# A change to a kernel

A Trainium2 kernel in raw Bass. Each change is traced through the code before it is run; then its result is given, and at the end why.

## The inputs

The reference program's inputs, by name, type and shape:

~~~text
x: float32 [16, 256, 512]
ctx_2048: float32 [16, 256, 512]
mask_Bx1x2048_fk1: float32 [16, 1, 512]
L0_attn_w_q: float32 [512, 2048]
L0_attn_w_kv: float32 [512, 1024]
L0_attn_w_dense: float32 [2048, 512]
L0_xattn_Wq: float32 [256, 256]
L0_xattn_bq: float32 [256]
L0_xattn_Wk: float32 [256, 256]
L0_xattn_bk: float32 [256]
L0_xattn_Wv: float32 [256, 256]
L0_xattn_bv: float32 [256]
L0_ffn_Wg: float32 [8, 512]
L0_ffn_W1: float32 [8, 256, 512]
L0_ffn_W2: float32 [8, 512, 256]
L0_ffn_W3: float32 [8, 256, 512]
L0_ffn_bias: float32 [8]
~~~

## The kernel

This version passes the check below. Parts that the changes do not touch are left out, as marked.

~~~python
from contextlib import ExitStack
import concourse.bass as bass
from concourse import mybir
F32 = mybir.dt.float32
F32R = mybir.dt.float32r
BF16 = mybir.dt.bfloat16
I32 = mybir.dt.int32
ACT = mybir.ActivationFunctionType
ALU = mybir.AluOpType
AX = mybir.AxisListType
P = 128
BANK = 512
# ... lines 13 to 18 left out
def attention_phase(nc, x_rows, w_q, w_kv, w_dense, x1_rows, TOKENS, HIDDEN, SEQ, HEADS, GROUPS):
    D = P
    HALVES = 2
    G = GROUPS // HALVES
    HPG = HEADS // GROUPS
    NH = G * HPG
    TB = BANK // P
    KT = HIDDEN // P
# ... lines 27 to 34 left out
    with ExitStack() as ctx:
        def sb(name, shape, dt=F32):
            return ctx.enter_context(nc.sbuf_tensor(name, shape, dt))
        def psum(name, shape):
            return ctx.enter_context(nc.psum_tensor(name, shape, F32))
        def sem(name):
            return ctx.enter_context(nc.semaphore("a_" + name))
# ... lines 42 to 51 left out
        xn = sb("xn", [P, TB, HIDDEN])
        xT = [sb(f"xT_{s}", [P, KT, BANK], F32R) for s in "hl"]
# ... lines 54 to 59 left out
        ident = sb("ident", [P, P])
# ... lines 61 to 72 left out
        ps_c = psum("ps_c", [P, BANK])
        ps_d = psum("ps_d", [P, BANK])
        consts = sem("consts")
# ... lines 76 to 145 left out
        with nc.Block() as block:
# ... lines 147 to 149 left out
                def load_weights(half, which):
                    for n in which:
                        _high, _low, raw, src = chunks(half)[n]
                        sp.dma_start(raw, src).then_inc(w_loaded[n], 16)
# ... lines 154 to 223 left out
                def exponentials(t, u):
                    s = u % 2
                    act.wait_ge(max_done, UNITS * t + u + 1)
                    nc.scalar.activation(probs[:, s, 0:P], ps_s[s][:, 0:P], ACT.Exp, bias=negmax[:, s, 0:1],
                                         accum_out=rowsum[:, s, 0:1])
                    nc.scalar.activation(probs[:, s, P:3 * P], ps_s[s][:, P:3 * P], ACT.Exp,
                                         bias=negmax[:, s, 1:2], accum_out=rowsum[:, s, 1:2]).then_inc(exp_done, 1)
# ... lines 231 to 234 left out
                def weights_high(half, n):
                    high, _low, raw, _src = chunks(half)[n]
                    act.wait_ge(w_loaded[n], 16 * (half + 1))
                    nc.scalar.activation(high, raw, ACT.Copy).then_inc(w_high, 1)
# ... lines 239 to 285 left out
            def _(dve):
                def low(dst, ps, h):
                    return nc.vector.tensor_tensor(dst, ps, h.bitcast(F32), ALU.subtract)
                def row_stats(t, n):
                    if n == 0:
                        dve.wait_ge(x_loaded, 16 * (t + 1))
                    nc.vector.bn_stats(stats[:, n, :], x_in[:, n, :]).then_inc(stats_done, 1)
# ... lines 293 to 346 left out
                def weights_low(half, n):
                    high, low_part, raw, _src = chunks(half)[n]
                    dve.wait_ge(w_high, half * NCH + n + 1)
                    nc.vector.tensor_tensor(low_part, raw, high.bitcast(F32), ALU.subtract).then_inc(w_low, 1)
# ... lines 351 to 478 left out
                def transposes(t, u):
                    s = u % 2
                    pe.wait_ge(probs_done_first, UNITS * t + u + 1)
                    pe.wait_ge(probs_done, UNITS * t + u + 1)
                    for j in range(3):
                        ins = nc.tensor.transpose(ps_pT[s][:, j * P:(j + 1) * P], probs[:, s, j * P:(j + 1) * P], ident[:])
                    ins.then_inc(pT_filled, 1)
# ... lines 486 to 559 left out
def cross_attention_phase(nc, x1_seq, context_seq, mask, mask_cols, w_qT, b_q, w_kT, b_k, w_vT, b_v, aux_dram, rinv_dram, x2_seq):
    B, C, T = x1_seq.shape
# ... lines 562 to 577 left out
    with ExitStack() as ctx:
        def sb(name, shape, dt=F32):
            return ctx.enter_context(nc.sbuf_tensor("b_" + name, shape, dt))
        def psum(name, shape):
            return ctx.enter_context(nc.psum_tensor("b_" + name, shape, F32))
        def sem(name):
            return ctx.enter_context(nc.semaphore("b_" + name))
# ... lines 585 to 590 left out
        bias = {n: sb(f"bias_{n}", [P, 2]) for n in "qk"}
# ... lines 592 to 594 left out
        xn = sb("xn", [P, CT, T])
        xs = [sb(f"x_{s}", [P, CT, T], F32R) for s in "hl"]
        cs = [sb(f"c_{s}", [P, CT, T], F32R) for s in "hl"]
        raw = {n: sb(f"raw_{n}", [P, 2, T]) for n in "qk"}
# ... lines 599 to 610 left out
        ident = sb("ident", [P, P])
# ... lines 612 to 625 left out
        consts = sem("consts")
# ... lines 627 to 675 left out
        TILES = ["k0", "k1", "q0", "q1"]
# ... lines 677 to 699 left out
        def tile_no(b, name):
# ... lines 701 to 709 left out
        SCORES = {"prologue": [("M", q, k, p) for q in (2, 3) for k in range(TBL) for p in range(2)],
# ... lines 711 to 719 left out
        SLOTS = {k: slots(k) for k in SCORES}
# ... lines 721 to 723 left out
        def user_before(where, before, fill):
            i = SCORES[where].index(fill)
            mine = SLOTS[where][i]
# ... lines 727 to 748 left out
        with nc.Block() as block:
# ... lines 750 to 900 left out
            def _(pool):
# ... lines 902 to 939 left out
                def rows(seq, b, j):
# ... lines 941 to 1007 left out
            def _(act):
# ... lines 1009 to 1022 left out
                def normalised(b):
# ... lines 1024 to 1026 left out
                    for k in range(CT):
                        nc.scalar.activation(xn[:, k, :], x_in[:, k, :], ACT.Identity, bias=shift[:, k:k + 1],
                                             scale=rstd[:, k:k + 1]).then_inc(xn_done, 1)
# ... lines 1030 to 1090 left out
            def _(dve):
                dve.wait_ge(w_loaded, 16 * 20)
                for n, name in enumerate("qk"):
                    dve.wait_ge(w_high, n + 1)
                    for k in range(CT):
                        for p in range(2):
                            cols = (slice(None), k, slice(p * P, (p + 1) * P))
                            ins = nc.vector.tensor_tensor(
# ... lines 1099 to 1159 left out
                def split_maxima(g):
                    highs, lows = (nm_split[:, :, :, s, :].rearrange("t k i p -> t k p i") for s in range(2))
# ... lines 1162 to 1165 left out
                def reciprocal(g):
                    dve.wait_ge(sums_loaded, 16 * (g + 1))
                    nc.vector.reciprocal(rsum[:], sums[:]).then_inc(r_step, 1)
                    dve.wait_ge(r_step, g + 1)
# ... lines 1170 to 1209 left out
            def _(pe):
# ... lines 1211 to 1264 left out
                def max_scores(where, before, b, q, k, p):
# ... lines 1266 to 1269 left out
                    for i in range(2):
                        rows = slice(SIDE * i, SIDE * i + MAXROWS)
# ... lines 1272 to 1274 left out
                def exp_scores(where, before, b, q, k, p):
# ... lines 1276 to 1278 left out
                    for i in range(2):
                        rows = slice(SIDE * i, SIDE * i + EXPROWS)
# ... lines 1281 to 1335 left out
def in_steps(eng, steps, step, first=2, last=2):
# ... lines 1337 to 1350 left out
def experts_scratch(nc):
    E, T, H = 8, 4096, 512
    return [nc.dram_tensor("rows_by_expert", [E * (T + P) + P, H + 4], F32, kind="Internal").ap()]
def experts_phase(nc, out, w_gT, w_13T, w_2T, bias, rows):
    GT, H = BANK, out.shape[1]
    GROUPS = (out.shape[0] - P) // GT
    x2_rows = out[0:GROUPS * GT].rearrange("(g n) h -> g n h", n=GT)
    T = GROUPS * GT
    E = w_gT.shape[1]
    FF = w_2T.shape[1]
    TB = GT // P
    KT = H // P
    FT = FF // P
    assert GT == BANK and 2 * FF == BANK and H == BANK and E == GROUPS
    REGION = T + P
    PAD_ROW = E * REGION
    W0, W1, BEST, TOKEN, ROW = H, H + 1, H + 2, H + 3, H + 4
    TILES = 2 * T // P + E - 1
    PASSES = ((0, 0), (0, 1), (1, 0))
    with ExitStack() as ctx:
        def sb(name, shape, dt=F32):
            return ctx.enter_context(nc.sbuf_tensor("c_" + name, shape, dt))
        def early(tensors, place_of):
            with ExitStack() as at_first:
# ... lines 1375 to 1384 stand in the diff
        w2_loaded = ctx.enter_context(nc.semaphore("c_w2_loaded"))
        ident = sb("ident", [P, P])
        tile_expert = sb("tile_expert", [P, TILES])
# ... lines 1388 to 1406 stand in the diff
            return ctx.enter_context(nc.sbuf_tensor("r_" + name, shape, dt))
        def psum(name, shape):
# ... lines 1409 to 1415 stand in the diff
        minus_half = sb("minus_half", [P, TB])
        stats = sb("stats", [P, GROUPS, TB, 6])
        mv = sb("mv", [P, GROUPS, TB, 2])
        rstd = sb("rstd", [P, GROUPS, TB])
        shift = sb("shift", [P, GROUPS, TB])
# ... lines 1421 to 1452 stand in the diff
        n_tiles = sb("n_tiles", [P, E])
        first_tile = sb("first_tile", [P, E + 1])
        more_rows = sb("more_rows", [P, E, STEPS])
        tile_row = sb("tile_row", [P, TILES])
        tile_first = sb("tile_first", [P, TILES])
        tile_used = sb("tile_used", [P, TILES])
        tile_opens = sb("tile_opens", [P, TILES])
# ... lines 1460 to 1467 stand in the diff
        wg_high = sem("wg_high")
        wg_low = sem("wg_low")
        x2_loaded = [sem(f"x2_loaded{i}") for i in range(6)]
        w13_loaded = sem("w13_loaded")
        w13_high = sem("w13_high")
# ... lines 1473 to 1480 left out
        xT_low = sem("xT_low")
        logits_out = sem("logits_out")
        logits_copied = sem("logits_copied")
        logits_done = sem("logits_done")
        ez_done = sem("ez_done")
        route = sem("route")
        chosen_done = sem("chosen_done")
        counted = sem("counted")
        placed = sem("placed")
        scattered = [sem(f"scattered{i}") for i in range(6)]
        pads_placed = sem("pads_placed")
        padded = [sem(f"padded{i}") for i in range(2)]
        pad_tile_out = sem("pad_tile_out")
        spare_cleared = sem("spare_cleared")
        table = sem("table")
# ... lines 1496 to 1504 stand in the diff
            @block.sync
            def _(sp):
                def load(G):
                    sp.dma_start(group_rows(G)[:, :, 0:H], x2_rows[G].rearrange("(n p) h -> p n h", p=P)).then_inc(x2_loaded[SLOTS[G]], 16)
                load(0)
                sp.dma_start(wg_raw[:], w_gT.rearrange("(k p) e -> p k e", p=P)).then_inc(small_loaded, 16)
# ... lines 1511 to 1522 stand in the diff
                for e in range(0, E, 2):
                    r = sp.value_load(pad_row_int[0:1, e:e + 1], min_val=e * REGION, max_val=e * REGION + T)
                    sp.dma_start(rows[bass.ds(r, P), :], pad_rows[:]).then_inc(padded[0], 16)
                sp.wait_ge(pad_tile_out, 16)
                sp.wait_ge(spare_cleared, 16)
                sp.wait_ge(padded[0], 16 * E // 2)
# ... lines 1529 to 1534 stand in the diff
                nc.gpsimd.memset(minus_half[:], -0.5).then_inc(consts, 1)
                nc.gpsimd.memset(ones_bf[:], 1.0).then_inc(consts, 1)
                nc.gpsimd.memset(before_bf[:], 1.0).then_inc(consts, 1)
# ... lines 1538 to 1546 stand in the diff
                    pool.wait_ge(aggr_done, TB * (G + 1))
                    nc.gpsimd.tensor_scalar(rstd[:, G], mv[:, G, :, 1], LN_EPS, None, ALU.add).then_inc(norm_step, 1)
                    pool.wait_ge(norm_step, 3 * G + 1)
                    nc.gpsimd.tensor_tensor(rstd[:, G], rstd[:, G], minus_half[:], ALU.pow).then_inc(norm_step, 1)
                    pool.wait_ge(norm_step, 3 * G + 2)
                    nc.gpsimd.tensor_tensor(shift[:, G], mv[:, G, :, 0], rstd[:, G], ALU.mult).then_inc(norm_step, 1)
# ... lines 1553 to 1564 stand in the diff
                                        pattern=[[1, P]], channel_multiplier=-1).then_inc(consts, 1)
                nc.gpsimd.affine_select(out=lower[:], in_=lower[:], compare_op=ALU.is_gt, fill=0.0, base=0,
# ... lines 1567 to 1591 stand in the diff
                        nc.scalar.activation(group_rows(G)[:, n, 0:H], group_rows(G)[:, n, 0:H], ACT.Identity,
                                             bias=shift[:, G, n:n + 1], scale=rstd[:, G, n:n + 1]).then_inc(xn_done, 1)
                def highs(G):
                    if G >= 2:
                        act.wait_ge(logits_out, G - 1)
# ... lines 1597 to 1626 stand in the diff
                    act.dma_start(rows[bass.ds(r, P), :], pad_rows[:]).then_inc(padded[1], 16)
            @block.vector
            def _(dve):
                steps = [0]
                v = nc.vector
                def then(ins):
                    steps[0] += 1
                    ins.then_inc(route, 1)
                    dve.wait_ge(route, steps[0])
                def row_stats(G):
                    dve.wait_ge(x2_loaded[SLOTS[G]], 16 * uses(G))
                    for n in range(TB):
                        v.bn_stats(stats[:, G, n, :], group_rows(G)[:, n, 0:H]).then_inc(stats_done, 1)
                    dve.wait_ge(stats_done, TB * (G + 1))
                    for n in range(TB):
                        v.bn_aggr(mv[:, G, n, :], stats[:, G, n, :]).then_inc(aggr_done, 1)
                def lows(G):
                    for j in range(KT):
# ... lines 1645 to 1716 stand in the diff
                                     times_128[:, None, :].to_broadcast([P, E, STEPS]), ALU.is_gt))
                v.memset(first_tile[:, 0:1], 0.0)
                then(v.tensor_reduce(n_tiles[:], more_rows[:], AX.X, ALU.add))
                for e in range(E):
                    then(v.tensor_tensor(first_tile[:, e + 1:e + 2], first_tile[:, e:e + 1], n_tiles[:, e:e + 1], ALU.add))
                then(v.tensor_tensor(started[:], tile_no[:, :, None].to_broadcast([P, TILES, E - 1]),
                                     first_tile[:, None, 1:E].to_broadcast([P, TILES, E - 1]), ALU.is_ge))
                then(v.tensor_reduce(tile_expert[:], started[:], AX.X, ALU.add))
# ... lines 1725 to 1729 left out
                then(v.tensor_tensor(tile_opens[:], tile_first[:], tile_used[:], ALU.mult))
                then(v.tensor_scalar(tile_opens[:], tile_opens[:], 0.0, None, ALU.is_equal))
                for i in range(2):
                    then(v.tensor_scalar(sent[:, i, :], halves[:, 1 - i:1 - i + TILES], -16.0, None, ALU.add))
                    then(v.tensor_tensor(sent[:, i, :], sent[:, i, :], tile_opens[:], ALU.mult))
                    then(v.tensor_scalar(sent_before[:, i, :], sent[:, i, :], 16.0, None, ALU.add))
                then(v.tensor_scalar(tile_row[:], tile_expert[:], float(REGION), -float(PAD_ROW), ALU.mult, ALU.add))
# ... lines 1737 to 1747 stand in the diff
                        ins.then_inc(xT_filled, 1)
                def logits(G):
                    pe.wait_ge(xT_low, KT * (G + 1))
                    for j in range(KT):
                        for m, (a, c) in enumerate(PASSES):
                            ins = nc.tensor.matmul(ps_rT[:], wg[a][:, j, :], xT[G % 2][c][:, j, :],
# ... lines 1754 to 1790 stand in the diff
        def sb(name, shape, dt=F32):
            return ctx.enter_context(nc.sbuf_tensor("e_" + name, shape, dt))
        def psum(name, shape):
            return ctx.enter_context(nc.psum_tensor("e_" + name, shape, F32))
        def sem(name):
            return ctx.enter_context(nc.semaphore("e_" + name))
        row = [sb(f"row{i}", [P, ROW]) for i in range(2)]
        xT = [sb(f"xT_{s}", [P, 2, KT, P], F32R) for s in "hl"]
# ... lines 1799 to 1806 left out
        weight = [sb(f"weight{i}", [P, 1]) for i in range(2)]
        place = [sb(f"place{i}", [P, 1]) for i in range(2)]
        place_int = [sb(f"place_int{i}", [P, 1], I32) for i in range(2)]
# ... lines 1810 to 1812 left out
        ps_y = [psum(f"ps_y{i}", [P, H]) for i in range(2)]
# ... lines 1814 to 1817 left out
        h_filled = sem("h_filled")
        gate_done = sem("gate_done")
# ... lines 1820 to 1826 stand in the diff
        y_copied = sem("y_copied")
        y_out = [sem(f"y_out{i}") for i in range(2)]
# ... lines 1829 to 1831 left out
        with nc.Block() as block:
            @block.sync
            def _(sp):
                def tile(u, t, i):
# ... lines 1836 to 1839 left out
                    sp.dma_start(row[i][:], rows[bass.ds(r, P), :]).then_inc(row_loaded[i], 16)
                in_steps(sp, TILES, tile, last=1)
            @block.gpsimd
            def _(pool):
                def add_to_tokens(u, i):
# ... lines 1845 to 1848 left out
                    nc.gpsimd.indirect_dma_start(out, bass.IndirectOffsetOnAxis(place_int[i][:], 0), y[i][:], None,
                                                 compute_op=ALU.add).then_inc(y_out[i], 16)
# ... lines 1851 to 1853 left out
                for n in range(2):
                    nc.gpsimd.dma_start(tag[n][:], ident[:, 0:1]).then_inc(y_out[n], 16)
# ... lines 1856 to 1860 left out
            def _(act):
                def high(u, i):
                    act.wait_ge(x_transposed, u + 1)
                    nc.scalar.activation(xT[0][:, i], ps_x[i][:], ACT.Copy).then_inc(x_high, 1)
                def gT_copy(u):
                    act.wait_ge(g_transposed, u + 1)
                    nc.scalar.activation(gT[:], ps_g[:], ACT.Copy).then_inc(gT_done, 1)
                def tile(u, t, i):
                    if not isinstance(u, int) or u:
                        gT_copy(u - 1)
                    if not isinstance(u, int) or u < TILES - 1:
                        high(u + 1, 1 - i)
                    act.wait_ge(h_filled, u + 1)
# ... lines 1874 to 1885 stand in the diff
            def _(dve):
                S = 3
                def low(u, i):
                    dve.wait_ge(x_high, u + 1)
                    nc.vector.tensor_tensor(xT[1][:, i], ps_x[i][:], xT[0][:, i].bitcast(F32), ALU.subtract).then_inc(x_low, 1)
                def meta(u, t, i):
                    expert = tile_expert[:, u:u + 1] if isinstance(u, int) else tile_expert[:, bass.ds(u, 1)]
                    v = nc.vector
                    dve.wait_ge(row_loaded[i], 16 * (t + 1))
                    v.tensor_tensor(is_best[:], row[i][:, BEST:BEST + 1], expert, ALU.is_equal).then_inc(which, 1)
                    v.tensor_tensor(not_best[:], row[i][:, BEST:BEST + 1], expert, ALU.not_equal).then_inc(which, 1)
                    dve.wait_ge(which, S * u + 2)
                    v.tensor_tensor(best_weight[:], row[i][:, W0:W0 + 1], is_best[:], ALU.mult).then_inc(which, 1)
                    v.tensor_copy(place[i][:], row[i][:, TOKEN:TOKEN + 1])
                    dve.wait_ge(which, S * u + 3)
                    v.scalar_tensor_tensor(weight[i][:], row[i][:, W1:W1 + 1], not_best[:], best_weight[:],
                                           ALU.mult, ALU.add).then_inc(meta_done, 1)
                def y_copy(u, t, i):
                    if not isinstance(u, int) or u >= 2:
                        dve.wait_ge(y_out[i], 16 * t + 16)
                    nc.vector.tensor_copy(place_int[i][:], place[i][:]).then_inc(place_done, 1)
                    dve.wait_ge(y_filled, u + 1)
                    nc.vector.tensor_copy(y[i][:], ps_y[i][:]).then_inc(y_copied, 1)
                def tile(u, t, i):
# ... lines 1910 to 1915 left out
                    nc.vector.scalar_tensor_tensor(g[:], ps_h[i][:, FF:], weight[i][:], gate[:], ALU.mult,
                                                   ALU.mult).then_inc(g_done, 1)
# ... lines 1918 to 1923 left out
                def weights_low(e):
                    dve.wait_ge(w13_high, e - SPLIT_FIRST + 1)
                    nc.vector.tensor_tensor(w13[1][:, e], w13[1][:, e].bitcast(F32), w13[0][:, e].bitcast(F32),
                                            ALU.subtract).then_inc(w13_low, 1)
# ... lines 1928 to 1934 left out
                def transposes(u, t, i):
                    pe.wait_ge(row_loaded[i], 16 * (t + 1))
                    for j in range(KT):
                        ins = nc.tensor.transpose(ps_x[i][:, j, :], row[i][:, j * P:(j + 1) * P], ident[:])
                    ins.then_inc(x_transposed, 1)
# ... lines 1940 to 1990 left out
def decoder_layer(nc, x, context, mask, mask_cols, a_wq, a_wkv, a_wd, x_wq, x_bq, x_wk, x_bk, x_wv, x_bv,
                  f_wg, f_w13, f_w2, f_bias, out):
    B, S, H = x.shape
    GROUPS = 4
# ... lines 1995 to 2004 left out
def kernel(**inputs):
# ... lines 2006 to 2009 left out
    B, S, H = a["x"].shape
    C = a["L0_xattn_Wq"].shape[0]
# ... lines 2012 to 2040 left out
~~~

## The check

Each version is built for the chip and then run in the instruction-level simulator with its race detector on. The run must end, and the outputs must be finite and agree with the reference within bounds. A version can fail by a data race, a semaphore race, a deadlock, NaN or inf, wrong values, a read of memory that it has not written, or a refusal by the build. The simulator fills memory that was never written with NaN and refuses most reads of bytes that still belong to an earlier tile.

## Change 1, to the kernel above

~~~diff
--- before.py
+++ after.py
@@ -1375,10 +1375,10 @@
                 early_ones = [at_first.enter_context(nc.sbuf_tensor("c_" + name, shape, dt)) for name, shape, dt in tensors]
             return *early_ones, sb(*place_of)
         w13_high = sb("w13_h", [P, E, KT, 2 * FF], F32R)
-        SPLIT_FIRST = E // 2
+        RAW_FIRST, SPLIT_FIRST = E // 2, 2
         w13_raw, xn_b, above, equal, logits_T, started, w13_low = early([
-            ("w13_raw", [P, SPLIT_FIRST, KT, 2 * FF], F32), ("xn_b", [P, 2 * TB, ROW], F32), ("above", [P, 2 * TB, E, E], F32),
-            ("equal", [P, 2 * TB, E, E], F32), ("logits_T", [E, GT], F32), ("started", [P, TILES, E - 1], F32)], ("w13_l", [P, E, KT, 2 * FF], F32R))
+            ("w13_raw", [P, RAW_FIRST, KT, 2 * FF], F32), ("xn_b", [P, 2 * TB, ROW], F32), ("above", [P, TB, E, E], F32),
+            ("equal", [P, TB, E, E], F32), ("logits_T", [E, GT], F32), ("started", [P, TILES, E - 1], F32)], ("w13_l", [P, E, KT, 2 * FF], F32R))
         w13 = [w13_high, w13_low]
         *xT_parts, w2 = early([(f"xT{i}_{s}", [P, KT, GT], F32R) for i in range(2) for s in "hl"], ("w2", [P, E, FT, H]))
         xT = [xT_parts[0:2], xT_parts[2:4]]
@@ -1388,19 +1388,16 @@
         tile_expert_int = sb("tile_expert_int", [P, TILES], I32)
         tile_row_int = sb("tile_row_int", [P, TILES], I32)
         sent_before = sb("sent_before", [P, 2, TILES], I32)
-        route_tokens(nc, x2_rows, out, w_gT, w_13T, w_2T, bias, rows, w13, w13_raw, SPLIT_FIRST, xn_b, above, equal, logits_T, started, xT, w2,
+        route_tokens(nc, x2_rows, out, w_gT, w_13T, w_2T, bias, rows, w13, w13_raw, RAW_FIRST, SPLIT_FIRST, xn_b, above, equal, logits_T, started, xT, w2,
                      w2_loaded, ident, tile_expert, tile_expert_int, tile_row_int, sent_before,
                      GROUPS, GT, TB, KT, FT, T, H, E, REGION, PAD_ROW, W0, W1, BEST, TOKEN, ROW, TILES, PASSES)
-        run_experts(nc, rows, out, w_13T, w13, SPLIT_FIRST, w2, w2_loaded, ident, tile_expert, tile_expert_int, tile_row_int, sent_before,
+        run_experts(nc, rows, out, w_13T, w13, RAW_FIRST, SPLIT_FIRST, w2, w2_loaded, ident, tile_expert, tile_expert_int, tile_row_int, sent_before,
                     KT, FT, FF, H, E, W0, W1, BEST, TOKEN, ROW, TILES, PASSES)
-def route_tokens(nc, x2_rows, out, w_gT, w_13T, w_2T, bias, rows, w13, w13_raw, SPLIT_FIRST, xn_b, above, equal, logits_T, started, xT, w2, w2_loaded,
+def route_tokens(nc, x2_rows, out, w_gT, w_13T, w_2T, bias, rows, w13, w13_raw, RAW_FIRST, SPLIT_FIRST, xn_b, above, equal, logits_T, started, xT, w2, w2_loaded,
                  ident, tile_expert, tile_expert_int, tile_row_int, sent_before,
                  GROUPS, GT, TB, KT, FT, T, H, E, REGION, PAD_ROW, W0, W1, BEST, TOKEN, ROW, TILES, PASSES):
-    BATCHES = [(0,), (1, 2), (3, 4), (5, 6), (7,)]
     SLOTS = {0: 5, 1: 0, 2: 1, 3: 2, 4: 3, 5: 4, 6: 5, 7: 0}
-    LAST_OF = {batch[-1]: b for b, batch in enumerate(BATCHES)}
-    BB = 2 * TB
-    STATS_AHEAD, APPLY_AHEAD = 3, 2
+    STATS_AT = {2: 6, 3: 7}
     assert GROUPS == 8
     with ExitStack() as ctx:
         def sb(name, shape, dt=F32):
@@ -1409,7 +1406,7 @@
             return ctx.enter_context(nc.psum_tensor("r_" + name, shape, F32))
         def sem(name):
             return ctx.enter_context(nc.semaphore("r_" + name))
-        xn = [sb("xn_a", [P, BB, ROW]), xn_b, sb("xn_c", [P, BB, ROW])]
+        xn = [sb("xn_a", [P, 2 * TB, ROW]), xn_b, sb("xn_c", [P, 2 * TB, ROW])]
         wg_raw = sb("wg_raw", [P, KT, E])
         wg = [sb(f"wg_{s}", [P, KT, E], F32R) for s in "hl"]
         bias_b = sb("bias_b", [P, E])
@@ -1421,32 +1418,32 @@
         STEPS = T // P
         HALF_TILES = (TILES + 1) // 2
         assert TILES == 2 * HALF_TILES - 1
-        NUMS = E + BB + STEPS + TILES + 2 * HALF_TILES
+        NUMS = E + TB + STEPS + TILES + 2 * HALF_TILES
         nums_int = sb("nums_int", [P, NUMS], I32)
         nums = sb("nums", [P, NUMS])
         expert_no = nums[:, 0:E]
-        token_in_batch = nums[:, E:E + BB]
-        times_128 = nums[:, E + BB:E + BB + STEPS]
-        tile_no = nums[:, E + BB + STEPS:E + BB + STEPS + TILES]
-        halves = nums[:, E + BB + STEPS + TILES:]
+        token_in_group = nums[:, E:E + TB]
+        times_128 = nums[:, E + TB:E + TB + STEPS]
+        tile_no = nums[:, E + TB + STEPS:E + TB + STEPS + TILES]
+        halves = nums[:, E + TB + STEPS + TILES:]
         region_row = sb("region_row", [P, E])
         next_row = sb("next_row", [P, E])
         lower = sb("lower", [P, E, E])
         before_bf = sb("before_bf", [P, P], BF16)
         ones_bf = sb("ones_bf", [P, P], BF16)
-        chosen_bf = {n: sb(f"chosen{n}_bf", [P, n + 1, E], BF16) for n in (TB, BB)}
-        ez = sb("ez", [P, BB, E])
-        sig = sb("sig", [P, BB, E])
-        score = sb("score", [P, BB, E])
-        rank = sb("rank", [P, BB, E])
-        total = sb("total", [P, BB])
-        inv = sb("inv", [P, BB])
-        weight = sb("weight", [P, BB, E])
-        is_rank = sb("is_rank", [P, BB, 2, E])
-        picked = sb("picked", [P, BB, 2, E])
-        place = sb("place", [P, BB, E])
-        place_rank = sb("place_rank", [P, BB, 2])
-        place_int = [sb(f"place_int{b}", [P, BB, 2], I32) for b in range(len(BATCHES))]
+        chosen_bf = sb("chosen_bf", [P, TB + 1, E], BF16)
+        ez = sb("ez", [P, TB, E])
+        sig = sb("sig", [P, TB, E])
+        score = sb("score", [P, TB, E])
+        rank = sb("rank", [P, TB, E])
+        total = sb("total", [P, TB])
+        inv = sb("inv", [P, TB])
+        weight = sb("weight", [P, TB, E])
+        is_rank = sb("is_rank", [P, TB, 2, E])
+        picked = sb("picked", [P, TB, 2, E])
+        place = sb("place", [P, TB, E])
+        place_rank = sb("place_rank", [P, TB, 2])
+        place_int = [sb(f"place_int{G}", [P, TB, 2], I32) for G in range(GROUPS)]
         pad_rows = sb("pad_rows", [P, ROW])
         pad_row_int = sb("pad_row_int", [P, E], I32)
         n_rows = sb("n_rows", [P, E])
@@ -1460,8 +1457,8 @@
         sent = sb("sent", [P, 2, TILES])
         ps_x = [psum(f"ps_x{i}", [P, BANK]) for i in range(4)]
         ps_rT = psum("ps_rT", [E, GT])
-        ps_r = psum("ps_r", [P, BB, E])
-        ps_c = psum("ps_c", [P, BB + 1, E])
+        ps_r = psum("ps_r", [P, TB, E])
+        ps_c = psum("ps_c", [P, TB + 1, E])
         consts = sem("consts")
         numbers = sem("numbers")
         small_loaded = sem("small_loaded")
@@ -1496,9 +1493,6 @@
         def group_rows(G):
             slot = SLOTS[G]
             return xn[slot // 2][:, slot % 2 * TB:(slot % 2 + 1) * TB, :]
-        def batch_rows(b):
-            slot = SLOTS[BATCHES[b][0]]
-            return xn[slot // 2][:, slot % 2 * TB:slot % 2 * TB + len(BATCHES[b]) * TB, :]
         def uses(G):
             return sum(SLOTS[g] == SLOTS[G] for g in range(G + 1))
         with nc.Block() as block:
@@ -1511,12 +1505,14 @@
                 sp.dma_start(bias_b[:], bias.to_broadcast([P, E])).then_inc(small_loaded, 16)
                 for G in range(1, 6):
                     load(G)
-                sp.wait_ge(scattered[SLOTS[6]], 16 * 2 * TB)
-                load(6)
+                for e in range(RAW_FIRST):
+                    sp.dma_start(w13_raw[:, e], w_13T[e].rearrange("(k p) f -> p k f", p=P)).then_inc(w13_loaded, 16)
+                for G in (6, 7):
+                    sp.wait_ge(scattered[SLOTS[G]], 16 * 2 * TB)
+                    load(G)
+                sp.wait_ge(numbers, 7)
                 sp.dma_start(rows[PAD_ROW:PAD_ROW + P], pad_rows[:]).then_inc(pad_tile_out, 16)
                 sp.dma_start(out[T:T + P], pad_rows[:, 0:H]).then_inc(spare_cleared, 16)
-                sp.wait_ge(scattered[SLOTS[7]], 16 * 2 * TB)
-                load(7)
                 sp.wait_ge(logits_out, GROUPS)
                 sp.dma_start(w2[:], w_2T.rearrange("e (k p) h -> p e k h", p=P)).then_inc(w2_loaded, 16)
                 sp.wait_ge(pads_placed, 1)
@@ -1529,6 +1525,7 @@
                 sp.wait_ge(padded[1], 16 * E // 2)
                 for G in (6, 7, 2, 3, 4, 5):
                     sp.wait_ge(scattered[SLOTS[G]], 16 * 2 * TB * uses(G))
+                sp.wait_ge(w13_loaded, 16 * RAW_FIRST)
             @block.gpsimd
             def _(pool):
                 nc.gpsimd.memset(ident[:], 0.0).then_inc(consts, 1)
@@ -1538,9 +1535,8 @@
                 nc.gpsimd.memset(lower[:], 1.0).then_inc(consts, 1)
                 nc.gpsimd.memset(pad_rows[:, 0:BEST], 0.0).then_inc(consts, 1)
                 nc.gpsimd.memset(pad_rows[:, BEST:TOKEN], -1.0).then_inc(consts, 1)
-                nc.gpsimd.memset(chosen_bf[TB][:], 0.0).then_inc(consts, 1)
-                nc.gpsimd.memset(chosen_bf[BB][:], 0.0).then_inc(consts, 1)
-                pool.wait_ge(consts, 9)
+                nc.gpsimd.memset(chosen_bf[:], 0.0).then_inc(consts, 1)
+                pool.wait_ge(consts, 8)
                 nc.gpsimd.affine_select(out=ident[:], in_=ident[:], compare_op=ALU.not_equal, fill=1.0, base=0,
                                         pattern=[[-1, P]], channel_multiplier=1).then_inc(consts, 1)
                 def shifts(G):
@@ -1553,12 +1549,10 @@
                     pool.wait_ge(norm_step, 3 * G + 3)
                     nc.gpsimd.tensor_scalar(shift[:, G], shift[:, G], -1.0, None, ALU.mult).then_inc(shift_done, 1)
                 def send(G):
-                    b = next(b for b, batch in enumerate(BATCHES) if G in batch)
-                    n0 = BATCHES[b].index(G) * TB
-                    pool.wait_ge(placed, b + 1)
+                    pool.wait_ge(placed, G + 1)
                     for n in range(TB):
                         for k in range(2):
-                            nc.gpsimd.indirect_dma_start(rows, bass.IndirectOffsetOnAxis(place_int[b][:, n0 + n, k:k + 1], 0),
+                            nc.gpsimd.indirect_dma_start(rows, bass.IndirectOffsetOnAxis(place_int[G][:, n, k:k + 1], 0),
                                                          group_rows(G)[:, n, :], None).then_inc(scattered[SLOTS[G]], 16)
                 shifts(0)
                 nc.gpsimd.affine_select(out=before_bf[:], in_=before_bf[:], compare_op=ALU.is_gt, fill=0.0, base=0,
@@ -1567,25 +1561,24 @@
                                         pattern=[[1, E], [-1, E]], channel_multiplier=0).then_inc(consts, 1)
                 shifts(1)
                 at = 0
-                for step, count, per_partition in ((1, E, 0), (P, BB, 1), (P, STEPS, 0), (1, TILES, 0)):
+                for step, count, per_partition in ((1, E, 0), (P, TB, 1), (P, STEPS, 0), (1, TILES, 0)):
                     nc.gpsimd.iota(nums_int[:, at:at + count], pattern=[[step, count]], base=0,
                                    channel_multiplier=per_partition).then_inc(numbers, 1)
                     at += count
                 nc.gpsimd.iota(nums_int[:, at:at + 2 * HALF_TILES], pattern=[[16, HALF_TILES], [0, 2]], base=16,
                                channel_multiplier=0).then_inc(numbers, 1)
-                shifts(2)
-                shifts(3)
+                for G in range(2, 6):
+                    shifts(G)
                 send(0)
-                for G in (4, 5, 6):
-                    shifts(G)
                 send(1)
+                send(2)
+                shifts(6)
+                send(3)
                 shifts(7)
-                for G in range(2, GROUPS):
+                for G in range(4, GROUPS):
                     send(G)
             @block.scalar
             def _(act):
-                for e in range(SPLIT_FIRST):
-                    act.dma_start(w13_raw[:, e], w_13T[e].rearrange("(k p) f -> p k f", p=P)).then_inc(w13_loaded, 16)
                 def apply(G):
                     act.wait_ge(shift_done, G + 1)
                     for n in range(TB):
@@ -1597,30 +1590,41 @@
                     for j in range(KT):
                         act.wait_ge(xT_filled, KT * G + j + 1)
                         nc.scalar.activation(xT[G % 2][0][:, j, :], ps_x[j][:], ACT.Copy).then_inc(xT_high, 1)
+                def copy_logits(G):
+                    act.wait_ge(logits_out, G + 1)
+                    if G:
+                        act.wait_ge(logits_done, G)
+                    nc.scalar.activation(logits_T[:], ps_rT[:], ACT.Copy).then_inc(logits_copied, 1)
+                def exponentials(G):
+                    act.wait_ge(logits_done, G + 1)
+                    if G:
+                        act.wait_ge(chosen_done, G)
+                    nc.scalar.activation(ez[:], ps_r[:], ACT.Exp, scale=-1.0).then_inc(ez_done, 1)
+                def weights_high(e):
+                    act.wait_ge(w13_loaded, 16 * RAW_FIRST)
+                    nc.scalar.activation(w13[0][:, e], w13_raw[:, e], ACT.Copy).then_inc(w13_high, 1)
                 apply(0)
                 act.wait_ge(small_loaded, 32)
                 nc.scalar.activation(wg[0][:], wg_raw[:], ACT.Copy).then_inc(wg_high, 1)
                 apply(1)
                 highs(0)
                 for G in range(GROUPS):
-                    act.wait_ge(logits_out, G + 1)
-                    if G:
-                        act.wait_ge(logits_done, G)
-                    nc.scalar.activation(logits_T[:], ps_rT[:], ACT.Copy).then_inc(logits_copied, 1)
-                    if G < GROUPS - 1:
-                        highs(G + 1)
-                    if G in LAST_OF:
-                        b = LAST_OF[G]
-                        nb = TB * len(BATCHES[b])
-                        act.wait_ge(logits_done, G + 1)
-                        if b:
-                            act.wait_ge(placed, b)
-                        nc.scalar.activation(ez[:, 0:nb], ps_r[:, 0:nb], ACT.Exp, scale=-1.0).then_inc(ez_done, 1)
-                    if G + APPLY_AHEAD < GROUPS:
-                        apply(G + APPLY_AHEAD)
-                    if G < SPLIT_FIRST:
-                        act.wait_ge(w13_loaded, 16 * SPLIT_FIRST)
-                        nc.scalar.activation(w13[0][:, G], w13_raw[:, G], ACT.Copy).then_inc(w13_high, 1)
+                    if G == 0:
+                        apply(2)
+                        apply(3)
+                    copy_logits(G)
+                    if G == 0:
+                        highs(1)
+                    exponentials(G)
+                    if G == 0:
+                        apply(4)
+                        apply(5)
+                    if G in (4, 5):
+                        apply(G + 2)
+                    if G + 2 < GROUPS:
+                        highs(G + 2)
+                    if 1 <= G <= SPLIT_FIRST:
+                        weights_high(G - 1)
                 act.wait_ge(pads_placed, 1)
                 for e in range(1, E, 2):
                     r = act.value_load(pad_row_int[0:1, e:e + 1], min_val=e * REGION, max_val=e * REGION + T)
@@ -1645,72 +1649,70 @@
                         dve.wait_ge(xT_high, KT * G + j + 1)
                         v.tensor_tensor(xT[G % 2][1][:, j, :], ps_x[j][:], xT[G % 2][0][:, j, :].bitcast(F32),
                                         ALU.subtract).then_inc(xT_low, 1)
-                def w13_low_part(e):
+                def weights_low(e):
                     dve.wait_ge(w13_high, e + 1)
                     v.tensor_tensor(w13[1][:, e], w13_raw[:, e], w13[0][:, e].bitcast(F32), ALU.subtract).then_inc(w13_low, 1)
-                def choose(b):
-                    nb = TB * len(BATCHES[b])
-                    n = slice(0, nb)
-                    mine = score[:, n, :, None].to_broadcast([P, nb, E, E])
-                    other = score[:, n, None, :].to_broadcast([P, nb, E, E])
-                    dve.wait_ge(ez_done, b + 1)
-                    then(v.tensor_scalar(ez[:, n], ez[:, n], 1.0, None, ALU.add))
-                    then(v.reciprocal(sig[:, n], ez[:, n]))
-                    then(v.tensor_tensor(score[:, n], sig[:, n], bias_b[:, None, :].to_broadcast([P, nb, E]), ALU.add))
-                    v.tensor_tensor(above[:, n], other, mine, ALU.is_gt)
-                    then(v.tensor_tensor(equal[:, n], other, mine, ALU.is_equal))
-                    then(v.tensor_tensor(equal[:, n], equal[:, n], lower[:, None, :, :].to_broadcast([P, nb, E, E]), ALU.mult))
-                    then(v.tensor_tensor(above[:, n], above[:, n], equal[:, n], ALU.add))
-                    then(v.tensor_reduce(rank[:, n], above[:, n], AX.X, ALU.add))
-                    v.tensor_scalar(chosen_bf[nb][:, n, :], rank[:, n], 1.5, None, ALU.is_lt).then_inc(chosen_done, 1)
-                def place_rows(b):
-                    nb = TB * len(BATCHES[b])
-                    n = slice(0, nb)
-                    x = batch_rows(b)
+                def choose(G):
+                    mine = score[:, :, :, None].to_broadcast([P, TB, E, E])
+                    other = score[:, :, None, :].to_broadcast([P, TB, E, E])
+                    dve.wait_ge(ez_done, G + 1)
+                    then(v.tensor_scalar(ez[:], ez[:], 1.0, None, ALU.add))
+                    then(v.reciprocal(sig[:], ez[:]))
+                    then(v.tensor_tensor(score[:], sig[:], bias_b[:, None, :].to_broadcast([P, TB, E]), ALU.add))
+                    v.tensor_tensor(above[:], other, mine, ALU.is_gt)
+                    then(v.tensor_tensor(equal[:], other, mine, ALU.is_equal))
+                    then(v.tensor_tensor(equal[:], equal[:], lower[:, None, :, :].to_broadcast([P, TB, E, E]), ALU.mult))
+                    then(v.tensor_tensor(above[:], above[:], equal[:], ALU.add))
+                    then(v.tensor_reduce(rank[:], above[:], AX.X, ALU.add))
+                    v.tensor_scalar(chosen_bf[:, 0:TB, :], rank[:], 1.5, None, ALU.is_lt).then_inc(chosen_done, 1)
+                def place_rows(G):
+                    x = group_rows(G)
                     for r in range(2):
-                        v.tensor_scalar(is_rank[:, n, r, :], rank[:, n], float(r), None, ALU.is_equal)
-                    then(v.scalar_tensor_tensor(weight[:, n], rank[:, n], 1.5, sig[:, n], ALU.is_lt, ALU.mult))
-                    then(v.tensor_reduce(total[:, n], weight[:, n], AX.X, ALU.add))
-                    then(v.reciprocal(inv[:, n], total[:, n]))
-                    then(v.tensor_tensor(weight[:, n], weight[:, n], inv[:, n, None].to_broadcast([P, nb, E]), ALU.mult))
-                    then(v.tensor_tensor(picked[:, n], is_rank[:, n], weight[:, n, None, :].to_broadcast([P, nb, 2, E]), ALU.mult))
-                    then(v.tensor_reduce(x[:, :, W0:W1 + 1], picked[:, n], AX.X, ALU.add))
-                    then(v.tensor_tensor(place[:, n], is_rank[:, n, 0, :], expert_no[:, None, :].to_broadcast([P, nb, E]), ALU.mult))
-                    then(v.tensor_reduce(x[:, :, BEST], place[:, n], AX.X, ALU.add))
-                    v.tensor_scalar(x[:, :, TOKEN], token_in_batch[:, n], float(GT * BATCHES[b][0]), None, ALU.add)
-                    dve.wait_ge(counted, b + 1)
-                    then(v.tensor_tensor(place[:, n], ps_c[:, n, :], next_row[:, None, :].to_broadcast([P, nb, E]), ALU.add))
-                    then(v.tensor_tensor(picked[:, n], is_rank[:, n], place[:, n, None, :].to_broadcast([P, nb, 2, E]), ALU.mult))
-                    then(v.tensor_reduce(place_rank[:, n], picked[:, n], AX.X, ALU.add))
-                    then(v.tensor_tensor(next_row[:], next_row[:], ps_c[:, nb, :], ALU.add))
-                    v.tensor_copy(place_int[b][:, n], place_rank[:, n]).then_inc(placed, 1)
-                for G in range(2):
-                    row_stats(G)
+                        v.tensor_scalar(is_rank[:, :, r, :], rank[:], float(r), None, ALU.is_equal)
+                    then(v.scalar_tensor_tensor(weight[:], rank[:], 1.5, sig[:], ALU.is_lt, ALU.mult))
+                    then(v.tensor_reduce(total[:], weight[:], AX.X, ALU.add))
+                    then(v.reciprocal(inv[:], total[:]))
+                    then(v.tensor_tensor(weight[:], weight[:], inv[:, :, None].to_broadcast([P, TB, E]), ALU.mult))
+                    then(v.tensor_tensor(picked[:], is_rank[:], weight[:, :, None, :].to_broadcast([P, TB, 2, E]), ALU.mult))
+                    then(v.tensor_reduce(x[:, :, W0:W1 + 1], picked[:], AX.X, ALU.add))
+                    then(v.tensor_tensor(place[:], is_rank[:, :, 0, :], expert_no[:, None, :].to_broadcast([P, TB, E]), ALU.mult))
+                    then(v.tensor_reduce(x[:, :, BEST], place[:], AX.X, ALU.add))
+                    v.tensor_scalar(x[:, :, TOKEN], token_in_group, float(GT * G), None, ALU.add)
+                    dve.wait_ge(counted, G + 1)
+                    then(v.tensor_tensor(place[:], ps_c[:, 0:TB, :], next_row[:, None, :].to_broadcast([P, TB, E]), ALU.add))
+                    then(v.tensor_tensor(picked[:], is_rank[:], place[:, :, None, :].to_broadcast([P, TB, 2, E]), ALU.mult))
+                    then(v.tensor_reduce(place_rank[:], picked[:], AX.X, ALU.add))
+                    then(v.tensor_tensor(next_row[:], next_row[:], ps_c[:, TB, :], ALU.add))
+                    v.tensor_copy(place_int[G][:], place_rank[:]).then_inc(placed, 1)
+                def constants():
+                    dve.wait_ge(numbers, 5)
+                    v.tensor_copy(nums[:], nums_int[:]).then_inc(numbers, 1)
+                    dve.wait_ge(numbers, 6)
+                    dve.wait_ge(consts, 11)
+                    v.tensor_scalar(region_row[:], expert_no, float(REGION), None, ALU.mult)
+                    v.tensor_scalar(next_row[:], expert_no, float(REGION), None, ALU.mult)
+                    v.memset(times_128[:, 0:1], -1.0)
+                    v.tensor_scalar(pad_rows[:, TOKEN:ROW], token_in_group[:, 0:1], float(T), None, ALU.add).then_inc(numbers, 1)
+                    dve.wait_ge(numbers, 7)
+                row_stats(0)
+                row_stats(1)
                 dve.wait_ge(wg_high, 1)
                 v.tensor_tensor(wg[1][:], wg_raw[:], wg[0][:].bitcast(F32), ALU.subtract).then_inc(wg_low, 1)
                 row_stats(2)
-                for G in range(GROUPS + 1):
-                    if G < GROUPS:
-                        lows(G)
-                    if G == 0:
-                        dve.wait_ge(numbers, 5)
-                        v.tensor_copy(nums[:], nums_int[:]).then_inc(numbers, 1)
-                        dve.wait_ge(numbers, 6)
-                        dve.wait_ge(consts, 12)
-                        v.tensor_scalar(region_row[:], expert_no, float(REGION), None, ALU.mult)
-                        v.tensor_scalar(next_row[:], expert_no, float(REGION), None, ALU.mult)
-                        v.memset(times_128[:, 0:1], -1.0)
-                        v.tensor_scalar(pad_rows[:, TOKEN:ROW], token_in_batch[:, 0:1], float(T), None, ALU.add).then_inc(numbers, 1)
-                        dve.wait_ge(numbers, 7)
-                    if G - 1 in LAST_OF:
-                        choose(LAST_OF[G - 1])
-                    if G + STATS_AHEAD < GROUPS:
-                        row_stats(G + STATS_AHEAD)
-                    if 1 <= G <= SPLIT_FIRST:
-                        w13_low_part(G - 1)
-                    if G - 1 in LAST_OF:
-                        place_rows(LAST_OF[G - 1])
-                dve.wait_ge(placed, len(BATCHES))
+                row_stats(3)
+                lows(0)
+                constants()
+                row_stats(4)
+                row_stats(5)
+                lows(1)
+                for G in range(GROUPS):
+                    choose(G)
+                    place_rows(G)
+                    if G + 2 < GROUPS:
+                        lows(G + 2)
+                    if G in STATS_AT:
+                        row_stats(STATS_AT[G])
+                dve.wait_ge(placed, GROUPS)
                 v.tensor_copy(pad_row_int[:], next_row[:]).then_inc(pads_placed, 1)
                 then(v.tensor_tensor(n_rows[:], next_row[:], region_row[:], ALU.subtract))
                 then(v.tensor_tensor(more_rows[:], n_rows[:, :, None].to_broadcast([P, E, STEPS]),
@@ -1737,11 +1739,15 @@
                 then(v.scalar_tensor_tensor(tile_row[:], tile_first[:], float(P), tile_row[:], ALU.mult, ALU.add))
                 then(v.tensor_tensor(tile_row[:], tile_row[:], tile_used[:], ALU.mult))
                 then(v.tensor_scalar(tile_row_int[:], tile_row[:], float(PAD_ROW), None, ALU.add))
+                for e in range(SPLIT_FIRST):
+                    weights_low(e)
                 dve.wait_ge(w13_low, SPLIT_FIRST)
             @block.tensor
             def _(pe):
                 def transposes(G):
                     pe.wait_ge(xn_done, TB * (G + 1))
+                    if G:
+                        pe.wait_ge(xT_low, KT * G)
                     for j in range(KT):
                         for n in range(TB):
                             ins = nc.tensor.transpose(ps_x[j][:, n * P:(n + 1) * P], group_rows(G)[:, n, j * P:(j + 1) * P], ident[:])
@@ -1754,37 +1760,36 @@
                                                    start=(j == 0 and m == 0), stop=(j == KT - 1 and m == 2))
                     ins.then_inc(logits_out, 1)
                 def logits_rows(G):
-                    b = next(b for b, batch in enumerate(BATCHES) if G in batch)
-                    n0 = BATCHES[b].index(G) * TB
-                    if b and n0 == 0:
-                        pe.wait_ge(ez_done, b)
+                    if G:
+                        pe.wait_ge(ez_done, G)
                     pe.wait_ge(logits_copied, G + 1)
                     for n in range(TB):
-                        ins = nc.tensor.transpose(ps_r[:, n0 + n, :], logits_T[:, n * P:(n + 1) * P], ident[0:E, 0:E])
+                        ins = nc.tensor.transpose(ps_r[:, n, :], logits_T[:, n * P:(n + 1) * P], ident[0:E, 0:E])
                     ins.then_inc(logits_done, 1)
-                def count(b):
-                    nb = TB * len(BATCHES[b])
-                    chosen = chosen_bf[nb]
-                    pe.wait_ge(chosen_done, b + 1)
-                    nc.tensor.matmul(ps_c[:, 0:nb + 1, :], before_bf[:], chosen[:], start=True, stop=False)
-                    for s in range(1, nb + 1):
-                        ins = nc.tensor.matmul(ps_c[:, s:nb + 1, :], ones_bf[:], chosen[:, 0:nb + 1 - s, :],
-                                               start=False, stop=(s == nb))
+                def count(G):
+                    if G:
+                        pe.wait_ge(placed, G)
+                    pe.wait_ge(chosen_done, G + 1)
+                    nc.tensor.matmul(ps_c[:], before_bf[:], chosen_bf[:], start=True, stop=False)
+                    for n in range(1, TB + 1):
+                        ins = nc.tensor.matmul(ps_c[:, n:TB + 1, :], ones_bf[:], chosen_bf[:, 0:TB + 1 - n, :],
+                                               start=False, stop=(n == TB))
                     ins.then_inc(counted, 1)
-                pe.wait_ge(consts, 10)
+                pe.wait_ge(consts, 9)
                 transposes(0)
                 pe.wait_ge(wg_low, 1)
-                for G in range(GROUPS):
+                logits(0)
+                transposes(1)
+                logits_rows(0)
+                pe.wait_ge(consts, 11)
+                for G in range(1, GROUPS):
+                    if G + 1 < GROUPS:
+                        transposes(G + 1)
+                    count(G - 1)
                     logits(G)
-                    if G - 1 in LAST_OF:
-                        if G == 1:
-                            pe.wait_ge(consts, 12)
-                        count(LAST_OF[G - 1])
-                    if G < GROUPS - 1:
-                        transposes(G + 1)
                     logits_rows(G)
-                count(LAST_OF[GROUPS - 1])
-def run_experts(nc, rows, out, w_13T, w13, SPLIT_FIRST, w2, w2_loaded, ident, tile_expert, tile_expert_int, tile_row_int, sent_before,
+                count(GROUPS - 1)
+def run_experts(nc, rows, out, w_13T, w13, RAW_FIRST, SPLIT_FIRST, w2, w2_loaded, ident, tile_expert, tile_expert_int, tile_row_int, sent_before,
                 KT, FT, FF, H, E, W0, W1, BEST, TOKEN, ROW, TILES, PASSES):
     LAST_ROW = rows.shape[0] - P
     with ExitStack() as ctx:
@@ -1820,7 +1825,7 @@
         g_done = sem("g_done")
         g_transposed = sem("g_transposed")
         gT_done = sem("gT_done")
-        w13_loaded = {e: sem(f"w13_loaded{e}") for e in range(SPLIT_FIRST, E)}
+        w13_loaded = {e: sem(f"w13_loaded{e}") for e in range(RAW_FIRST, E)}
         w13_high = sem("w13_high")
         w13_low = sem("w13_low")
         y_filled = sem("y_filled")
@@ -1874,12 +1879,17 @@
                     nc.scalar.activation(gate[:], ps_h[i][:, 0:FF], ACT.Silu).then_inc(gate_done, 1)
                     if isinstance(u, int) and SPLIT_FIRST <= u + 2 < E:
                         weights_high(u + 2)
+                    if isinstance(u, int) and RAW_FIRST + 2 + u < E:
+                        load_weights(RAW_FIRST + 2 + u)
                 def weights_high(e):
-                    act.wait_ge(w13_loaded[e], 16)
+                    if e >= RAW_FIRST:
+                        act.wait_ge(w13_loaded[e], 16)
                     nc.scalar.activation(w13[0][:, e], w13[1][:, e].bitcast(F32), ACT.Copy).then_inc(w13_high, 1)
-                for e in range(SPLIT_FIRST, E):
+                def load_weights(e):
                     act.dma_start(w13[1][:, e].bitcast(F32), w_13T[e].rearrange("(k p) f -> p k f", p=P)).then_inc(w13_loaded[e], 16)
                 high(0, 0)
+                load_weights(RAW_FIRST)
+                load_weights(RAW_FIRST + 1)
                 in_steps(act, TILES, tile, first=E, last=3)
                 gT_copy(TILES - 1)
             @block.vector
~~~

### Trace

1. Hunks in order.
- Allocation: `RAW_FIRST, SPLIT_FIRST = E // 2, 2` gives 4 and 2; `w13_raw` keeps 4 experts; `above` and `equal` shrink to `TB`.
- Signatures pass `RAW_FIRST`; `BATCHES`, `LAST_OF` and `batch_rows` go; `STATS_AT = {2: 6, 3: 7}` comes.
- `nums`, `chosen_bf`, `ez` through `place_int`, `ps_r` and `ps_c` become per group.
- SP: raw weight loads move here from ACT; loads 6 and 7 reorder; a wait on `numbers` 7 and one on `w13_loaded` 64 appear.
- Pool: one memset fewer; the `shifts`/`send` order changes.
- ACT: `copy_logits`, `exponentials`, `weights_high` and a new loop.
- DVE: per-group `choose`/`place_rows`, `constants`, `weights_low` at the end.
- PE: `transposes` waits on `xT_low`; per-group `count`; new order.
- Experts: semaphores for 4 to 7, staged `load_weights`, raw experts 2 and 3 read from `w13[1]`.

2. Space and overlay. E=8, KT=4, 2·FF=512, so one expert is 4·512·4 = 8192 B. `w13_raw` is 32768 B, `xn_b` 8·516·4 = 16512, `above` and `equal` 1024 each, `logits_T` 2048, and `started` 71·7·4 = 1988. The sum is 55364 B, under the 65536 B of `w13_l`. The group buffers shrink, so the space does not grow.

3. Constants. Pool now issues eight memsets, then `pool.wait_ge(consts, 8)`; the `ident` select makes 9, `before_bf` 10, `lower` 11. PE waits 9 before its first transpose and 11 before `count(0)`; DVE waits 11 in `constants()` before `lower` is read in `choose(0)`. `numbers` gets five iotas, then 6 and 7 from DVE. SP's `sp.wait_ge(numbers, 7)` is therefore met only after `pad_rows[:, TOKEN:ROW]` is written, and the consts wait before it covers the memsets. NUMS = 8+4+32+71+72 matches the iota counts.

4. Could the start deadlock? DVE does stats 0 to 3, then `lows(0)`, which needs ACT `highs(0)` and PE `transposes(0)`; both need only `apply(0)`. ACT next runs `apply(2)` and `apply(3)`, needing shifts 2 and 3; Pool reaches these after the iotas, without waiting on DVE `constants()`. PE does `logits(0)`, then `transposes(1)` at `xT_low` 4. ACT does `copy_logits(0)`, `highs(1)` and `exponentials(0)`; PE's `logits_rows(0)` needs only `logits_copied` 1. DVE's stats 4 and 5 precede `lows(1)`, so ACT's `apply(4)` and `apply(5)` are fed. No cycle here.

5. Trip G=1. PE: `transposes(2)` needs `xn_done` 12 and `xT_low` 8; `count(0)` needs `chosen_done` 1, from `choose(0)` after `ez_done` 1; then `logits(1)`. DVE: `place_rows(0)` waits `counted` 1, then `lows(2)`. ACT: `highs(2)` needs `logits_out` 1 and `transposes(2)`, so `lows(2)` proceeds. ACT's `highs(3)` needs PE's `transposes(3)`, which waits `xT_low` 12, that is `lows(2)`. That is already upstream.

6. Middle trips. Group 6 uses slot 5, group 7 slot 0. Pool `send(0)` (placed 1) gives `scattered[5]` 128, so SP loads 6. DVE's `row_stats(6)` follows `place_rows(2)` and `lows(4)`; Pool's `shifts(6)` follows `send(2)`, needing placed 3, already made. `send(3)` needs placed 4, and DVE reaches it after `row_stats(6)`, which does not depend on `send(3)`. `choose(3)` needs `ez_done` 4, and ACT's `apply(6)` stands only at G=4, so ACT has already issued it. ACT at G=4 needs `shift_done` 7; `shifts(6)` is ahead of `send(3)` and available. `shifts(7)` needs `row_stats(7)`, after `lows(5)` on DVE at G=3; `highs(5)` is ACT G=3, also available.

7. Last trips. `highs(7)` at ACT G=5 needs PE `transposes(7)` at G=6, waiting `xT_low` 28 = `lows(6)` at DVE G=4, after `place_rows(4)` (`counted` 5, PE G=5). PE's `count(4)` needs `ez_done` 5, ACT G=4. At G=7 PE skips transposes, runs `count(6)`, `logits(7)`, `logits_rows(7)` and the closing `count(7)`. Every trip ends.

8. Reuse hazards. `ps_x`: the new `pe.wait_ge(xT_low, KT * G)` follows DVE's last read; each low waited on its ACT high. `ps_rT`: `logits(G)` follows `logits_rows(G-1)`, which waited `logits_copied` G. `ps_r`: `ez_done` G. `ps_c`: `placed` G, incremented after the last `ps_c` read inside a `then`. `chosen_bf`: `choose(G)` follows `counted` G on DVE. `ez`: ACT waits `chosen_done` G. `logits_T`: `logits_done` G. `xT[G % 2]`: `highs` waits `logits_out` G-1, and `lows` waits on the high. Columns W0 to TOKEN of slots 5 and 0 are rewritten after the `x2_loaded` wait in `row_stats(6)` and `row_stats(7)`, which follows the scatters. All of these close.

9. Is the count right? `start=True` covers all five slots of `ps_c`, then n=1..4 add `ones_bf` over `chosen_bf[:, 0:5-n]`; slot 4 of `chosen_bf` is memset to zero and `choose` writes only 0:4. Slot 4 of `ps_c` gets the full sum. By the Trainium skill's PSUM page, one `first_mm` clears the bank's bits and later matmuls accumulate; the `ps_r` transposes do not rely on accumulation. Tokens: p + 128n + 512G. Correct.

10. Raw weights. SP increments `w13_loaded` four times and ACT waits for all 64, so no partial-count problem of the sort the skill's DMA page warns about. ACT splits experts 0 and 1 at G=1 and 2; DVE's `weights_low` reads `w13_raw[:, e]` and writes `w13[1][:, e]`, the same bytes if both start at one address; the passing version, which wrote `w13[1][:, 0]` while `w13_raw[:, 1]` was still to be used, shows that they do.

11. Experts 2 and 3: `weights_high(2)` at tile 0 reads `w13[1][:, 2].bitcast(F32)` with no semaphore wait. Who wrote it? SP's DMA, under the name `w13_raw`, not `w13_l`. SP ends its routing block with `sp.wait_ge(w13_loaded, 16 * RAW_FIRST)`, and the expert phase is a later block. The bytes are written and nothing overwrote them: `xn_b` and the rest start above 32 KiB. A check of ownership by allocation could refuse this read; the overlay is a raw allocation, with both addresses fixed, and no printed line shows such tracking here. The doubt stays open.

12. Expert schedule. Loads 4 and 5 are issued first, 6 at tile 0, 7 at tile 1; `weights_high(4)` runs at tile 2 and waits `w13_loaded[4]`, 7 at tile 5. Their destinations overlay `xn_b`, whose scatters SP awaited. DVE waits `e - SPLIT_FIRST + 1`: e=2 gives 1, e=7 gives 6, matching six ACT increments. Each expert gets at least one tile through `times_128[0] = -1`, so tile u needs expert ≤ u. The calls of `weights_low` and PE's wait are left out.

13. Weighing. No cycle, race or wrong index was found. The riskiest new access is the read of `w13[1][:, 2]` and `[:, 3]` under another name, closed for order by SP's final `w13_loaded` wait; a refusal there (G) is the main alternative. The forecast is a pass.

Verdict before the run: it passes the check (chance of passing: 69 in 100).

### Result

The version read memory that it had not written, or went out of bounds.

~~~text
RuntimeError: Attempt to read data for sbuf tensor c_w13_l (id: 90) accessed memory that's potentially conflicting with
  - c_w13_raw (line 1375, 
~~~

## Trying a fix

Step 11 named this refusal and left it open: the read through `c_w13_l` (id 90) meets bytes held by `c_w13_raw`, allocated at line 1375, where the message is cut. SP must load experts 2 and 3 under `w13[1]`, which also serves the later `weights_low`.

~~~diff
--- before.py
+++ after.py
@@ -1507,5 +1507,6 @@
                     load(G)
                 for e in range(RAW_FIRST):
-                    sp.dma_start(w13_raw[:, e], w_13T[e].rearrange("(k p) f -> p k f", p=P)).then_inc(w13_loaded, 16)
+                    dst = w13_raw[:, e] if e < SPLIT_FIRST else w13[1][:, e].bitcast(F32)
+                    sp.dma_start(dst, w_13T[e].rearrange("(k p) f -> p k f", p=P)).then_inc(w13_loaded, 16)
                 for G in (6, 7):
                     sp.wait_ge(scattered[SLOTS[G]], 16 * 2 * TB)
~~~

Experts 2 and 3 are now written and read as `w13[1]`; routing reads only experts 0 and 1 of `w13_raw`. The four increments, the wait for 64 and the space stay the same, and the destination bytes end below `xn_b`. The passing version already wrote one expert of `w13[1]` while other experts of `w13_raw` were pending. The main risk is a second fault in the left-out calls of `weights_low` or PE's waits in the expert phase. Chance of passing: 85 in 100.

The patched version passed the check.

The run confirms that a load under `w13[1]` ends the refusal; the patched version was not run on a chip. The same data goes to the same bytes in the same order, so only the check is quieted. Nothing is given up, though experts 2 and 3 of `w13_raw` are now unused. "SP must load" is too strong: by the code, `weights_high` and `weights_low` could instead read a `w13_raw` passed to `run_experts`, which was not run. The forecast's main risk rests on left-out lines.

## Why change 1 failed

The rule is in the check's own text: most reads of bytes that still belong to an earlier tile are refused. Here the bytes had been written, and the read was refused all the same. In the passing kernel `SPLIT_FIRST` was `E // 2`, so routing rewrote all of 0 to 3 under `w13_l`.

By the code, only the checker objects: ACT had already passed `act.wait_ge(w13_loaded, 16 * RAW_FIRST)`, and the Trainium skill's DMA page says a full count means the data has landed.

The trace in hindsight. Step 11 found the exact read and its writer, then left the doubt open because "no printed line shows such tracking here". The check's description does print it. Comparing `weights_low(e)` over `range(SPLIT_FIRST)` with loads over `range(RAW_FIRST)` shows experts 2 and 3 never rewritten as `w13_l` in routing. Step 13 closed the access for order, named a refusal as the main alternative, and still forecast a pass.

Step 10's inference that the passing kernel proves equal addresses is weak; the order of the list given to `early` is the better ground.

Step 4 says that `highs(0)` and `transposes(0)` need only `apply(0)`. ACT issues `highs(0)` after `apply(1)`, so it needs `shifts(1)` too; `row_stats(1)` precedes `lows(0)` on DVE, so there is still no cycle.

Step 12 says the destinations of experts 4 to 7 overlay `xn_b`. With tensors packed as listed, `xn_b` spans 32768 to 49279: experts 4 and 5 and 128 bytes of 6. The rest of 6 covers `above`, `equal`, `logits_T` and all of `started`, and 7, from 57344, lies past the 55364 total.

To carry over. When a change touches overlaid buffers, for example by shortening the loop that rewrites data under the later name, list for each slice the name of its last write and of its next read. This check refuses most reads through the later name where the last write went through the earlier one, even where bytes and order are right.
